# Split-precision tail of the Gram matrix, Gram evacuation moved to the vector engine, split square row, and array warm-up

A Trainium2 kernel in raw Bass, reviewed for correctness before it was run.

## The reference

~~~python
import numpy as np
import jax
import jax.numpy as jnp
def _softmax(x, axis=-1):
    return jax.nn.softmax(x, axis=axis)
def _gelu(x):
    return jax.nn.gelu(x, approximate=True)
def _silu(x):
    return jax.nn.silu(x)
def _sigmoid(x):
    return jax.nn.sigmoid(x)
def _layernorm(x, axis=-1, eps=1e-05):
    m = jnp.mean(x, axis=axis, keepdims=True)
    v = jnp.var(x, axis=axis, keepdims=True)
    return (x - m) / jnp.sqrt(v + eps)
def _scatter_add(tgt, idx, src, axis=0):
    return tgt.at[idx].add(src)
def _segment_sum(src, seg, n):
    return jax.ops.segment_sum(src, seg, n)
kernel_name = 'mk_xattn_seq_d2_seqx_r8_6285d1'
def setup_inputs(seed: int=0):
    np.random.seed(seed)
    _w = jnp.asarray
    def _rec_inputs():
        import jax
        import jax.numpy as jnp
        _rk = jax.random.key(seed)
        x = 0.0002279 + 0.9999 * jax.random.normal(jax.random.fold_in(_rk, 1), (4, 256, 512), jnp.float32)
        _lenS = 256 - jax.random.randint(jax.random.fold_in(_rk, 7), (4,), 0, max(1, 256 // 4) + 1, jnp.int32)
        _lenS2 = 1601 - jax.random.randint(jax.random.fold_in(_rk, 8), (4,), 0, max(1, 1601 // 4) + 1, jnp.int32)
        _ctx_4096P = jax.random.normal(jax.random.fold_in(_rk, 11), (4, 16, 512), jnp.float32)
        _ctx_4096c = jax.random.dirichlet(jax.random.fold_in(_rk, 511), 0.3 * jnp.ones((16,), jnp.float32), (4, 1601))
        _ctx_4096t = jnp.einsum('bsk,bkd->bsd', _ctx_4096c, _ctx_4096P)
        _ctx_4096t = _ctx_4096t * jax.lax.rsqrt(jnp.mean(jnp.square(_ctx_4096t)) + 1e-12) * 0.953939
        ctx_4096 = -0.000702761 + 1.00443 * (_ctx_4096t + 0.3 * jax.random.normal(jax.random.fold_in(_rk, 611), (4, 1601, 512), jnp.float32))
        fside_BxSxS_0 = -0.000132966 + 0.0502041 * jax.random.normal(jax.random.fold_in(_rk, 12), (4, 256, 256), jnp.float32)
        return (x, ctx_4096, fside_BxSxS_0)
    x, ctx_4096, fside_BxSxS_0 = _rec_inputs()
    def _L0_xattn_setup():
        import jax, jax.numpy as jnp
        import numpy as np
        K = 8
        NUM_BLOCKS = 4
        SLOPE = 0.01
        def _lrelu(x):
            return jnp.where(x >= 0, x, SLOPE * x)
        def _knn_indices(xyz, k):
            sq = jnp.sum(xyz * xyz, axis=1)
            d2 = sq[:, :, None] + sq[:, None, :] - 2.0 * jnp.einsum('bdn,bdm->bnm', xyz, xyz)
            _, idx = jax.lax.top_k(-d2, k)
            return idx
        def _group_point(p, idx_t):
            return jnp.take_along_axis(p[:, :, None, :], idx_t, axis=3)
        key = jax.random.key(seed)
        k1, k2, k3, k4 = jax.random.split(key, 4)
        b, n, d = (4, 512, 64)
        xyz = jax.random.normal(k1, (b, 3, n), dtype=jnp.float32)
        points = jax.random.normal(k2, (b, d, n), dtype=jnp.float32)
        w_center = jax.random.normal(k3, (NUM_BLOCKS, d, d), dtype=jnp.float32) * 0.05
        w_neighbor = jax.random.normal(k4, (NUM_BLOCKS, d, d), dtype=jnp.float32) * 0.05
        return {'xyz': xyz, 'points': points, 'w_center': w_center, 'w_neighbor': w_neighbor}
    _L0_xattn_all = _L0_xattn_setup()
    _L0_xattn_in = {k: v for k, v in _L0_xattn_all.items() if k in ()}
    del _L0_xattn_all
    def _L1_xattn_setup():
        import jax, jax.numpy as jnp
        import numpy as np
        K = 8
        NUM_BLOCKS = 4
        SLOPE = 0.01
        def _lrelu(x):
            return jnp.where(x >= 0, x, SLOPE * x)
        def _knn_indices(xyz, k):
            sq = jnp.sum(xyz * xyz, axis=1)
            d2 = sq[:, :, None] + sq[:, None, :] - 2.0 * jnp.einsum('bdn,bdm->bnm', xyz, xyz)
            _, idx = jax.lax.top_k(-d2, k)
            return idx
        def _group_point(p, idx_t):
            return jnp.take_along_axis(p[:, :, None, :], idx_t, axis=3)
        key = jax.random.key(seed)
        k1, k2, k3, k4 = jax.random.split(key, 4)
        b, n, d = (4, 512, 64)
        xyz = jax.random.normal(k1, (b, 3, n), dtype=jnp.float32)
        points = jax.random.normal(k2, (b, d, n), dtype=jnp.float32)
        w_center = jax.random.normal(k3, (NUM_BLOCKS, d, d), dtype=jnp.float32) * 0.05
        w_neighbor = jax.random.normal(k4, (NUM_BLOCKS, d, d), dtype=jnp.float32) * 0.05
        return {'xyz': xyz, 'points': points, 'w_center': w_center, 'w_neighbor': w_neighbor}
    _L1_xattn_all = _L1_xattn_setup()
    _L1_xattn_in = {k: v for k, v in _L1_xattn_all.items() if k in ()}
    del _L1_xattn_all
    return {'x': x, 'ctx_4096': ctx_4096, 'fside_BxSxS_0': fside_BxSxS_0}
def reference(x, ctx_4096, fside_BxSxS_0):
    import jax
    import jax.numpy as jnp
    def _L0_xattn_ref(xyz, points, w_center, w_neighbor):
        import jax, jax.numpy as jnp
        import numpy as np
        K = 8
        NUM_BLOCKS = 4
        SLOPE = 0.01
        def _lrelu(x):
            return jnp.where(x >= 0, x, SLOPE * x)
        def _knn_indices(xyz, k):
            sq = jnp.sum(xyz * xyz, axis=1)
            d2 = sq[:, :, None] + sq[:, None, :] - 2.0 * jnp.einsum('bdn,bdm->bnm', xyz, xyz)
            _, idx = jax.lax.top_k(-d2, k)
            return idx
        def _group_point(p, idx_t):
            return jnp.take_along_axis(p[:, :, None, :], idx_t, axis=3)
        idx = _knn_indices(xyz, K)
        idx_t = jnp.transpose(idx, (0, 2, 1))[:, None, :, :]
        for i in range(NUM_BLOCKS):
            shortcut = points
            p = _lrelu(points)
            g = _group_point(p, idx_t)
            c = jnp.einsum('oi,bin->bon', w_center[i], p)
            gn = jnp.einsum('oi,bikn->bokn', w_neighbor[i], g)
            points = (c + gn.sum(axis=2)) / (K + 1.0) + shortcut
        return points
    def _L1_xattn_ref(xyz, points, w_center, w_neighbor):
        import jax, jax.numpy as jnp
        import numpy as np
        K = 8
        NUM_BLOCKS = 4
        SLOPE = 0.01
        def _lrelu(x):
            return jnp.where(x >= 0, x, SLOPE * x)
        def _knn_indices(xyz, k):
            sq = jnp.sum(xyz * xyz, axis=1)
            d2 = sq[:, :, None] + sq[:, None, :] - 2.0 * jnp.einsum('bdn,bdm->bnm', xyz, xyz)
            _, idx = jax.lax.top_k(-d2, k)
            return idx
        def _group_point(p, idx_t):
            return jnp.take_along_axis(p[:, :, None, :], idx_t, axis=3)
        idx = _knn_indices(xyz, K)
        idx_t = jnp.transpose(idx, (0, 2, 1))[:, None, :, :]
        for i in range(NUM_BLOCKS):
            shortcut = points
            p = _lrelu(points)
            g = _group_point(p, idx_t)
            c = jnp.einsum('oi,bin->bon', w_center[i], p)
            gn = jnp.einsum('oi,bikn->bokn', w_neighbor[i], g)
            points = (c + gn.sum(axis=2)) / (K + 1.0) + shortcut
        return points
    x = _L0_xattn_ref(ctx_4096, x, fside_BxSxS_0, fside_BxSxS_0)
    x = _L1_xattn_ref(ctx_4096, x, fside_BxSxS_0, fside_BxSxS_0)
    return x
_drawn_inputs = setup_inputs
def setup_inputs(seed=0):
    import zlib
    import numpy as np
    out = dict(_drawn_inputs(seed))
    spreads = {}
    factors = {}
    for name, (base, spread) in spreads.items():
        noise = np.random.default_rng([zlib.crc32(name.encode()), seed]).standard_normal(out[name].shape)
        drawn = base * np.exp(spread * noise) if base else spread * noise
        out[name] = jnp.asarray(drawn.astype(out[name].dtype))
    for name, factor in factors.items():
        out[name] = (out[name] * factor).astype(out[name].dtype)
    return out
~~~

## The kernel before

This version passed the check below.

~~~python
import concourse.bass as bass
from concourse import mybir
from contextlib import ExitStack
def knn_blocks_kernel(nc: bass.Bass, x: bass.AP, ctx_4096: bass.AP, fside: bass.AP, out: bass.AP):
    fp32 = mybir.dt.float32
    fp32r = mybir.dt.float32r
    bf16 = mybir.dt.bfloat16
    ALU = mybir.AluOpType
    ACT = mybir.ActivationFunctionType
    P = 128
    B, C, N = x.shape
    POINT_DIM = ctx_4096.shape[1]
    BLOCKS = fside.shape[0]
    LAYERS = 2 * BLOCKS
    K = 8
    SLOPE = 0.01
    CH = C // P
    NB = N // P
    KT = POINT_DIM // P
    KREST = POINT_DIM - KT * P
    TAKEN = -3.4028234663852886e38
    CHUNKS = [range(0, 4), range(4, 8), range(8, KT + 1)]
    LOADS = [(0, 1, 0), (1, 1, 0), (2, 2, 0), (4, 4, 1), (8, 4, 2), (KT, 1, 2)]
    assert KT == 12 and NB == 4 and CH == 2 and K == 8
    es = ExitStack()
    with es:
        def sb(name, shape, dt):
            return es.enter_context(nc.sbuf_tensor(name, shape, dt))
        def sem(name):
            return es.enter_context(nc.semaphore(name))
        points = sb("points", [P, KT + 1, N], fp32)
        gram = sb("gram", [P, NB, N], fp32)
        dist = sb("dist", [P, NB, N], fp32)
        half_diag = sb("half_diag", [P, N], fp32)
        half_sq = sb("half_sq", [P, NB], fp32)
        top8 = sb("top8", [P, NB, K], fp32)
        marked = sb("marked", [P, NB, N], fp32)
        nbr = sb("nbr", [P, NB, N], bf16)
        adj = sb("adj", [P, B, NB, N], fp32r)
        ident = sb("ident", [P, P], fp32)
        ident_b = sb("ident_b", [P, P], bf16)
        ones = sb("ones", [P, P], fp32)
        eye_wide = sb("eye_wide", [P, 2 * N - P], fp32)
        w_raw = sb("w_raw", [P, BLOCKS, CH, C], fp32)
        w_t = sb("w_t", [P, BLOCKS, CH, C], fp32)
        state = sb("state", [P, B, CH, N], fp32)
        relu = sb("relu", [P, B, CH, N], fp32)
        y_hi = sb("y_hi", [P, 2, NB, C], fp32r)
        y_lo = sb("y_lo", [P, 2, NB, C], fp32r)
        bank = [es.enter_context(nc.psum_tensor(f"bank{i}", [P, N], fp32)) for i in range(8)]
        SQ_BANK, LOW_BANKS, TR_BANKS = 4, (5, 4), (4, 5)
        Y_BANKS = ((0, 1), (2, 3))
        OUT_BANKS = ((6, 7), (4, 5))
        FIRST_OUT_BANKS = ((6, 7), (6, 7))
        points_in = [sem(f"points_in_{n}") for n in range(len(LOADS))]
        w_in = sem("w_in")
        x_in = [sem(f"x_in_{b}") for b in range(B)]
        stored = sem("stored")
        eye_zeroed = sem("eye_zeroed")
        consts_ready = sem("consts_ready")
        w_turned = sem("w_turned")
        w_ready = sem("w_ready")
        chunk_used = sem("chunk_used")
        gram_done = sem("gram_done")
        gram_copied = sem("gram_copied")
        diag_ready = sem("diag_ready")
        sq_row_ready = sem("sq_row_ready")
        dist_ready = sem("dist_ready")
        low_turned = sem("low_turned")
        low_copied = sem("low_copied")
        marked_ready = sem("marked_ready")
        nbr_ready = sem("nbr_ready")
        nbr_turned = sem("nbr_turned")
        adj_ready = sem("adj_ready")
        relu_ready = sem("relu_ready")
        y_done = sem("y_done")
        y_hi_ready = sem("y_hi_ready")
        y_lo_ready = sem("y_lo_ready")
        out_done = sem("out_done")
        state_ready = sem("state_ready")
        block = es.enter_context(nc.Block())
        @block.sync
        def _(sp):
            def load_points(b, n):
                first, tiles, _ = LOADS[n]
                if first < KT:
                    src = ctx_4096[b, 0:KT * P, :].rearrange("(p t) c -> p t c", t=KT)[:, first:first + tiles, :]
                    dst = points[:, first:first + tiles, :]
                else:
                    src = ctx_4096[b, KT * P:POINT_DIM, :]
                    dst = points[0:KREST, KT, :]
                sp.dma_start(dst, src).then_inc(points_in[n], 16)
            for n in range(len(LOADS)):
                load_points(0, n)
            sp.dma_start(w_raw[:, :, :, :], fside.rearrange("l (h p) i -> p l h i", p=P)).then_inc(w_in, 16)
            for b in range(B):
                sp.dma_start(state[:, b, :, :], x[b, :, :].rearrange("(h p) n -> p h n", p=P)).then_inc(x_in[b], 16)
            with sp.Fori(1, B) as b:
                for n, (_, _, chunk) in enumerate(LOADS):
                    if chunk < 2:
                        sp.wait_ge(chunk_used, b * 2 - 1 + chunk)
                    else:
                        sp.wait_ge(gram_done, b * NB)
                    load_points(b, n)
            for b in range(B):
                for h in range(CH):
                    sp.wait_ge(state_ready, 2 * (B * (LAYERS - 1) + b) + h + 1)
                    sp.dma_start(out[b, h * P:(h + 1) * P, :], state[:, b, h, :]).then_inc(stored, 16)
            sp.wait_ge(stored, 16 * B * CH)
        @block.gpsimd
        def _(pool):
            pool.memset(ones[:, :], 1.0).then_inc(consts_ready, 1)
            pool.memset(ident[:, :], 0.0).then_inc(eye_zeroed, 1)
            pool.memset(ident_b[:, :], 0.0).then_inc(eye_zeroed, 1)
            pool.memset(eye_wide[:, :], 0.0).then_inc(eye_zeroed, 1)
            pool.wait_ge(eye_zeroed, 3)
            for tile in (ident[:, :], ident_b[:, :], eye_wide[:, N - P:N]):
                pool.affine_select(out=tile, in_=tile, compare_op=ALU.not_equal, fill=1.0, base=0,
                                   pattern=[[-1, P]], channel_multiplier=1).then_inc(consts_ready, 1)
        @block.tensor
        def _(pe):
            def gram_rows(b, chunk, i, first_batch=False):
                for t in CHUNKS[chunk]:
                    rows = P if t < KT else KREST
                    if i == 0:
                        for n, (first, _, _) in enumerate(LOADS):
                            if first == t:
                                pe.wait_ge(points_in[n], 16 * (b + 1))
                    if t == 0 and not first_batch:
                        pe.wait_ge(gram_copied, (b - 1) * NB + i + 1)
                    mm = nc.tensor.matmul(bank[i][:, 0:N - i * P], points[0:rows, t, i * P:(i + 1) * P],
                                          points[0:rows, t, i * P:N], start=(t == 0), stop=(t == KT))
                if chunk == 2:
                    mm.then_inc(gram_done, 1)
                elif i == NB - 1:
                    mm.then_inc(chunk_used, 1)
            def turn_weights(l):
                if l >= 2:
                    pe.wait_ge(w_ready, l - 1)
                for ih in range(CH):
                    for oh in range(CH):
                        mm = nc.tensor.transpose(bank[6 + l % 2][:, ih * C + oh * P:ih * C + (oh + 1) * P],
                                                 w_raw[:, l, oh, ih * P:(ih + 1) * P], ident[:, :])
                mm.then_inc(w_turned, 1)
            def square_row(b):
                pe.wait_ge(diag_ready, (b + 1) * NB)
                nc.tensor.matmul(bank[SQ_BANK][:, :], ones[:, :], half_diag[:, :],
                                 start=True, stop=True).then_inc(sq_row_ready, 1)
            def turn_distances(b):
                pe.wait_ge(dist_ready, (b + 1) * NB)
                for i, at in ((1, 0), (2, P)):
                    for j in range(i):
                        mm = nc.tensor.transpose(bank[LOW_BANKS[0]][:, at + j * P:at + (j + 1) * P],
                                                 dist[:, j, i * P:(i + 1) * P], ident[:, :])
                mm.then_inc(low_turned, 1)
                for j in range(NB - 1):
                    mm = nc.tensor.transpose(bank[LOW_BANKS[1]][:, j * P:(j + 1) * P],
                                             dist[:, j, (NB - 1) * P:N], ident[:, :])
                mm.then_inc(low_turned, 1)
            def turn_neighbours(b):
                pe.wait_ge(nbr_ready, (b + 1) * NB)
                for g in range(2):
                    pair = bank[TR_BANKS[g]][:, :].bitcast(bf16)
                    for jj in range(2):
                        for i in range(NB):
                            mm = nc.tensor.transpose(pair[:, jj * N + i * P:jj * N + (i + 1) * P],
                                                     nbr[:, i, (2 * g + jj) * P:(2 * g + jj + 1) * P], ident_b[:, :])
                    mm.then_inc(nbr_turned, 1)
            def y_step(s, w, b):
                pe.wait_ge(relu_ready, s + 1)
                for q in range(NB):
                    dst = bank[Y_BANKS[b % 2][q // 2]][:, (q % 2) * C:(q % 2 + 1) * C]
                    for h in range(CH):
                        mm = nc.tensor.matmul(dst, relu[:, b, h, q * P:(q + 1) * P], w_t[:, w, h, :],
                                              start=(h == 0), stop=(h == CH - 1))
                    if q % 2:
                        mm.then_inc(y_done, 1)
            def out_step(s, b, banks):
                for h in range(CH):
                    for q in range(NB):
                        if h == 0 and q % 2 == 0:
                            pe.wait_ge(y_lo_ready, 2 * s + q // 2 + 1)
                        for part in (y_hi, y_lo):
                            mm = nc.tensor.matmul(bank[banks[h]][:, :], part[:, b % 2, q, h * P:(h + 1) * P],
                                                  adj[:, b, q, :], start=(q == 0 and part is y_hi),
                                                  stop=(q == NB - 1 and part is y_lo))
                    mm.then_inc(out_done, 1)
            pe.wait_ge(consts_ready, 4)
            for i in range(NB):
                gram_rows(0, 0, i, first_batch=True)
            for i in range(NB):
                gram_rows(0, 1, i, first_batch=True)
            pe.wait_ge(w_in, 16)
            turn_weights(0)
            turn_weights(1)
            gram_rows(0, 2, 0, first_batch=True)
            turn_weights(2)
            turn_weights(3)
            for i in range(1, NB):
                gram_rows(0, 2, i, first_batch=True)
            with pe.Fori(1, B) as b:
                gram_rows(b, 0, 0)
                square_row(b - 1)
                for i in range(1, NB):
                    gram_rows(b, 0, i)
                turn_distances(b - 1)
                for i in range(NB):
                    gram_rows(b, 1, i)
                gram_rows(b, 2, 0)
                turn_neighbours(b - 1)
                for i in range(1, NB):
                    gram_rows(b, 2, i)
            pe.wait_ge(w_ready, BLOCKS)
            pe.wait_ge(gram_copied, (B - 1) * NB + 2)
            y_step(0, 0, 0)
            square_row(B - 1)
            pe.wait_ge(gram_copied, B * NB)
            y_step(1, 0, 1)
            turn_distances(B - 1)
            out_step(0, 0, FIRST_OUT_BANKS[0])
            y_step(2, 0, 2)
            pe.wait_ge(state_ready, 2)
            out_step(1, 1, FIRST_OUT_BANKS[1])
            y_step(3, 0, 3)
            pe.wait_ge(state_ready, 4)
            out_step(2, 2, FIRST_OUT_BANKS[0])
            turn_neighbours(B - 1)
            with pe.Fori(1, LAYERS) as l:
                for b in range(B):
                    y_step(l * B + b, l % BLOCKS, b)
                    if b == 0:
                        pe.wait_ge(adj_ready, 2 * B)
                    pe.wait_ge(state_ready, 2 * (l * B + b) - 2 * 2)
                    out_step(l * B + b - 1, (b - 1) % B, OUT_BANKS[(b - 1) % 2])
            pe.wait_ge(state_ready, 2 * (LAYERS * B - 2))
            out_step(LAYERS * B - 1, B - 1, OUT_BANKS[1])
        @block.scalar
        def _(act):
            def copy_gram(b, i):
                act.wait_ge(gram_done, b * NB + i + 1)
                nc.scalar.copy(gram[:, i, i * P:N], bank[i][:, 0:N - i * P]).then_inc(gram_copied, 1)
            def copy_low(b):
                act.wait_ge(low_turned, 2 * b + 1)
                nc.scalar.copy(dist[:, 1, 0:P], bank[LOW_BANKS[0]][:, 0:P]).then_inc(low_copied, 1)
                nc.scalar.copy(dist[:, 2, 0:2 * P], bank[LOW_BANKS[0]][:, P:3 * P]).then_inc(low_copied, 1)
                act.wait_ge(low_turned, 2 * b + 2)
                nc.scalar.copy(dist[:, 3, 0:3 * P], bank[LOW_BANKS[1]][:, 0:3 * P]).then_inc(low_copied, 1)
            def copy_adj(b):
                for g in range(2):
                    act.wait_ge(nbr_turned, 2 * b + g + 1)
                    nc.scalar.copy(adj[:, b, 2 * g:2 * g + 2, :],
                                   bank[TR_BANKS[g]][:, :].bitcast(bf16).rearrange("p (j n) -> p j n", j=2))\
                        .then_inc(adj_ready, 1)
            def y_high(s, b):
                for g in range(2):
                    act.wait_ge(y_done, 2 * s + g + 1)
                    nc.scalar.copy(y_hi[:, b % 2, 2 * g:2 * g + 2, :],
                                   bank[Y_BANKS[b % 2][g]][:, :].rearrange("p (q o) -> p q o", q=2))\
                        .then_inc(y_hi_ready, 1)
            for l in range(BLOCKS):
                act.wait_ge(w_turned, l + 1)
                nc.scalar.copy(w_t[:, l, :, :], bank[6 + l % 2][:, :].rearrange("p (h o) -> p h o", h=CH))\
                    .then_inc(w_ready, 1)
            with act.Fori(0, B - 1) as b:
                for i in range(NB):
                    copy_gram(b, i)
                copy_low(b)
                copy_adj(b)
            for i in range(NB):
                copy_gram(B - 1, i)
            y_high(0, 0)
            y_high(1, 1)
            copy_low(B - 1)
            y_high(2, 2)
            y_high(3, 3)
            copy_adj(B - 1)
            with act.Fori(1, LAYERS) as l:
                for b in range(B):
                    y_high(l * B + b, b)
        @block.vector
        def _(dve):
            def make_relu(b):
                nc.vector.scalar_tensor_tensor(relu[:, b, :, :], state[:, b, :, :], SLOPE, state[:, b, :, :],
                                               op0=ALU.mult, op1=ALU.max).then_inc(relu_ready, 1)
            def diagonals(b):
                for i in range(NB):
                    dve.wait_ge(gram_copied, b * NB + i + 1)
                    nc.vector.scalar_tensor_tensor(half_diag[:, i * P:(i + 1) * P], gram[:, i, i * P:(i + 1) * P], -0.5,
                                                   ident[:, :], op0=ALU.mult, op1=ALU.mult,
                                                   accum_out=half_sq[:, i:i + 1]).then_inc(diag_ready, 1)
            def distances(b):
                dve.wait_ge(diag_ready, (b + 1) * NB)
                dve.wait_ge(sq_row_ready, b + 1)
                for i in range(NB):
                    nc.vector.scalar_tensor_tensor(dist[:, i, i * P:N], bank[SQ_BANK][:, i * P:N], half_sq[:, i:i + 1],
                                                   gram[:, i, i * P:N], op0=ALU.add, op1=ALU.add)\
                        .then_inc(dist_ready, 1)
                dve.drain()
            def neighbours(b, i):
                nc.vector.max(top8[:, i, :], dist[:, i, :])
                dve.drain()
                nc.vector.match_replace(marked[:, i, :], top8[:, i, :], dist[:, i, :], TAKEN).then_inc(marked_ready, 1)
                if i < NB - 1:
                    dve.wait_ge(low_copied, b * (NB - 1) + i + 1)
                dve.wait_ge(marked_ready, b * NB + i + 1)
                nc.vector.scalar_tensor_tensor(nbr[:, i, :], marked[:, i, :], TAKEN,
                                               eye_wide[:, N - (i + 1) * P:2 * N - (i + 1) * P],
                                               op0=ALU.is_equal, op1=ALU.add).then_inc(nbr_ready, 1)
            def y_low(s, b):
                for g in range(2):
                    dve.wait_ge(y_hi_ready, 2 * s + g + 1)
                    nc.vector.tensor_tensor(y_lo[:, b % 2, 2 * g:2 * g + 2, :],
                                            bank[Y_BANKS[b % 2][g]][:, :].rearrange("p (q o) -> p q o", q=2),
                                            y_hi[:, b % 2, 2 * g:2 * g + 2, :].bitcast(fp32),
                                            ALU.subtract).then_inc(y_lo_ready, 1)
            def update(s, b, banks):
                for h in range(CH):
                    dve.wait_ge(out_done, 2 * s + h + 1)
                    nc.vector.scalar_tensor_tensor(state[:, b, h, :], bank[banks[h]][:, :], 1.0 / (K + 1),
                                                   state[:, b, h, :], op0=ALU.mult, op1=ALU.add)\
                        .then_inc(state_ready, 1)
            def update_and_relu(s, b, banks):
                update(s, b, banks)
                dve.wait_ge(state_ready, 2 * s + 2)
                make_relu(b)
            for b in range(B):
                dve.wait_ge(x_in[b], 16)
                make_relu(b)
            dve.wait_ge(consts_ready, 4)
            with dve.Fori(0, B - 1) as b:
                diagonals(b)
                distances(b)
                for i in range(NB):
                    neighbours(b, i)
            diagonals(B - 1)
            y_low(0, 0)
            distances(B - 1)
            y_low(1, 1)
            neighbours(B - 1, 0)
            neighbours(B - 1, 1)
            update_and_relu(0, 0, FIRST_OUT_BANKS[0])
            y_low(2, 2)
            neighbours(B - 1, 2)
            update_and_relu(1, 1, FIRST_OUT_BANKS[1])
            y_low(3, 3)
            neighbours(B - 1, 3)
            update_and_relu(2, 2, FIRST_OUT_BANKS[0])
            with dve.Fori(1, LAYERS) as l:
                for b in range(B):
                    y_low(l * B + b, b)
                    update_and_relu(l * B + b - 1, (b - 1) % B, OUT_BANKS[(b - 1) % 2])
            update(LAYERS * B - 1, B - 1, OUT_BANKS[1])
_INS = ['x', 'ctx_4096', 'fside_BxSxS_0']
_OUTS = [((4, 256, 512), 'float32')]
def kernel(**inputs):
    import numpy as _np
    import concourse.bacc as _bacc
    from concourse import mybir as _mybir
    from concourse.bass_utils import run_bass_kernel_spmd as _run
    nc = _bacc.Bacc("TRN2", target_bir_lowering=False, num_devices=1)
    arrays, args = {}, []
    for name in _INS:
        a = _np.ascontiguousarray(inputs[name])
        arrays[f"in_{name}_dram"] = a
        args.append(nc.dram_tensor(f"in_{name}_dram", a.shape, _mybir.dt.from_np(a.dtype), kind="ExternalInput").ap())
    for i, (shape, dtype) in enumerate(_OUTS):
        dt = _mybir.dt.from_np(_np.dtype(dtype))
        args.append(nc.dram_tensor(f"out_{i}_dram", shape, dt, kind="ExternalOutput").ap())
    knn_blocks_kernel(nc, *args)
    r = _run(nc, [arrays], core_ids=[0])
    return r.results[0]["out_0_dram"]
~~~

## The change

The 65 coordinate rows left over after twelve full contraction tiles no longer cost a full-price fp32 pass. Sixty-four of them are stored twice and split into fp32r high and low parts, so two full-height fp32r matmuls finish each Gram block. The last row is added as a rank-one term while the vector engine moves the block out of PSUM. The broadcast of the half squared norms uses the same high/low split, and a few bf16 matmuls warm the array while the first loads arrive.

~~~diff
--- before.py
+++ after.py
@@ -16,31 +16,42 @@
     SLOPE = 0.01
     CH = C // P
     NB = N // P
     KT = POINT_DIM // P
-    KREST = POINT_DIM - KT * P
+    HALF = P // 2
+    LAST = KT * P + HALF
+    WARM_UP = 7
     TAKEN = -3.4028234663852886e38
-    CHUNKS = [range(0, 4), range(4, 8), range(8, KT + 1)]
-    LOADS = [(0, 1, 0), (1, 1, 0), (2, 2, 0), (4, 4, 1), (8, 4, 2), (KT, 1, 2)]
-    assert KT == 12 and NB == 4 and CH == 2 and K == 8
+    CHUNKS = [range(0, 4), range(4, 8), range(8, KT)]
+    LOADS = [(0, 1, 0), (1, 1, 0), (2, 2, 0), (4, 4, 1), (8, 4, 2)]
+    assert KT == 12 and LAST == POINT_DIM - 1 and NB == 4 and CH == 2 and K == 8
     es = ExitStack()
     with es:
         def sb(name, shape, dt):
             return es.enter_context(nc.sbuf_tensor(name, shape, dt))
         def sem(name):
             return es.enter_context(nc.semaphore(name))
-        points = sb("points", [P, KT + 1, N], fp32)
+        points = sb("points", [P, KT, N], fp32)
+        rest = sb("rest", [P, N], fp32)
+        hi_lo = sb("hi_lo", [P, N], fp32r)
+        lo_hi = sb("lo_hi", [P, N], fp32r)
+        last_row = sb("last_row", [P, B, N], fp32)
+        last_col = sb("last_col", [P, B, NB], fp32)
+        scratch = sb("scratch", [P, P], fp32)
         gram = sb("gram", [P, NB, N], fp32)
         dist = sb("dist", [P, NB, N], fp32)
         half_diag = sb("half_diag", [P, N], fp32)
+        diag_hi = sb("diag_hi", [P, N], fp32r)
+        diag_lo = sb("diag_lo", [P, N], fp32r)
         half_sq = sb("half_sq", [P, NB], fp32)
         top8 = sb("top8", [P, NB, K], fp32)
         marked = sb("marked", [P, NB, N], fp32)
         nbr = sb("nbr", [P, NB, N], bf16)
         adj = sb("adj", [P, B, NB, N], fp32r)
         ident = sb("ident", [P, P], fp32)
         ident_b = sb("ident_b", [P, P], bf16)
-        ones = sb("ones", [P, P], fp32)
+        ones = sb("ones", [P, P], fp32r)
+        warm = sb("warm", [P, N], bf16)
         eye_wide = sb("eye_wide", [P, 2 * N - P], fp32)
         w_raw = sb("w_raw", [P, BLOCKS, CH, C], fp32)
         w_t = sb("w_t", [P, BLOCKS, CH, C], fp32)
         state = sb("state", [P, B, CH, N], fp32)
@@ -52,19 +63,27 @@
         Y_BANKS = ((0, 1), (2, 3))
         OUT_BANKS = ((6, 7), (4, 5))
         FIRST_OUT_BANKS = ((6, 7), (6, 7))
         points_in = [sem(f"points_in_{n}") for n in range(len(LOADS))]
+        rest_in = sem("rest_in")
+        last_in = sem("last_in")
         w_in = sem("w_in")
         x_in = [sem(f"x_in_{b}") for b in range(B)]
         stored = sem("stored")
         eye_zeroed = sem("eye_zeroed")
         consts_ready = sem("consts_ready")
+        warm_ready = sem("warm_ready")
+        last_col_ready = sem("last_col_ready")
+        rest_hi_ready = sem("rest_hi_ready")
+        rest_ready = sem("rest_ready")
         w_turned = sem("w_turned")
         w_ready = sem("w_ready")
         chunk_used = sem("chunk_used")
         gram_done = sem("gram_done")
-        gram_copied = sem("gram_copied")
+        gram_ready = sem("gram_ready")
         diag_ready = sem("diag_ready")
+        diag_hi_ready = sem("diag_hi_ready")
+        diag_split = sem("diag_split")
         sq_row_ready = sem("sq_row_ready")
         dist_ready = sem("dist_ready")
         low_turned = sem("low_turned")
         low_copied = sem("low_copied")
@@ -82,35 +101,39 @@
         @block.sync
         def _(sp):
             def load_points(b, n):
                 first, tiles, _ = LOADS[n]
-                if first < KT:
-                    src = ctx_4096[b, 0:KT * P, :].rearrange("(p t) c -> p t c", t=KT)[:, first:first + tiles, :]
-                    dst = points[:, first:first + tiles, :]
-                else:
-                    src = ctx_4096[b, KT * P:POINT_DIM, :]
-                    dst = points[0:KREST, KT, :]
-                sp.dma_start(dst, src).then_inc(points_in[n], 16)
+                src = ctx_4096[b, 0:KT * P, :].rearrange("(p t) c -> p t c", t=KT)
+                sp.dma_start(points[:, first:first + tiles, :], src[:, first:first + tiles, :])\
+                  .then_inc(points_in[n], 16)
+            def load_rest(b):
+                for half in range(2):
+                    sp.dma_start(rest[half * HALF:(half + 1) * HALF, :], ctx_4096[b, KT * P:LAST, :])\
+                      .then_inc(rest_in, 16)
             for n in range(len(LOADS)):
                 load_points(0, n)
+            load_rest(0)
             sp.dma_start(w_raw[:, :, :, :], fside.rearrange("l (h p) i -> p l h i", p=P)).then_inc(w_in, 16)
+            sp.dma_start(last_row[:, :, :], ctx_4096[:, LAST, :].partition_broadcast(P)).then_inc(last_in, 16)
             for b in range(B):
                 sp.dma_start(state[:, b, :, :], x[b, :, :].rearrange("(h p) n -> p h n", p=P)).then_inc(x_in[b], 16)
-            with sp.Fori(1, B) as b:
+            with sp.Fori(0, B - 1) as before:
+                sp.wait_ge(rest_ready, before * 2 + 2)
+                load_rest(before + 1)
                 for n, (_, _, chunk) in enumerate(LOADS):
                     if chunk < 2:
-                        sp.wait_ge(chunk_used, b * 2 - 1 + chunk)
+                        sp.wait_ge(chunk_used, before * 2 + 1 + chunk)
                     else:
-                        sp.wait_ge(gram_done, b * NB)
-                    load_points(b, n)
+                        sp.wait_ge(gram_done, before * NB + NB)
+                    load_points(before + 1, n)
             for b in range(B):
                 for h in range(CH):
                     sp.wait_ge(state_ready, 2 * (B * (LAYERS - 1) + b) + h + 1)
                     sp.dma_start(out[b, h * P:(h + 1) * P, :], state[:, b, h, :]).then_inc(stored, 16)
             sp.wait_ge(stored, 16 * B * CH)
         @block.gpsimd
         def _(pool):
-            pool.memset(ones[:, :], 1.0).then_inc(consts_ready, 1)
+            pool.memset(ones[:, :].bitcast(fp32), 1.0).then_inc(consts_ready, 1)
             pool.memset(ident[:, :], 0.0).then_inc(eye_zeroed, 1)
             pool.memset(ident_b[:, :], 0.0).then_inc(eye_zeroed, 1)
             pool.memset(eye_wide[:, :], 0.0).then_inc(eye_zeroed, 1)
             pool.wait_ge(eye_zeroed, 3)
@@ -120,18 +143,22 @@
         @block.tensor
         def _(pe):
             def gram_rows(b, chunk, i, first_batch=False):
                 for t in CHUNKS[chunk]:
-                    rows = P if t < KT else KREST
                     if i == 0:
                         for n, (first, _, _) in enumerate(LOADS):
                             if first == t:
                                 pe.wait_ge(points_in[n], 16 * (b + 1))
                     if t == 0 and not first_batch:
-                        pe.wait_ge(gram_copied, (b - 1) * NB + i + 1)
-                    mm = nc.tensor.matmul(bank[i][:, 0:N - i * P], points[0:rows, t, i * P:(i + 1) * P],
-                                          points[0:rows, t, i * P:N], start=(t == 0), stop=(t == KT))
+                        pe.wait_ge(gram_ready, b * NB - NB + i + 1)
+                    mm = nc.tensor.matmul(bank[i][:, 0:N - i * P], points[:, t, i * P:(i + 1) * P],
+                                          points[:, t, i * P:N], start=(t == 0), stop=False)
                 if chunk == 2:
+                    if i == 0:
+                        pe.wait_ge(rest_ready, 2 * (b + 1))
+                    for moving in (hi_lo, lo_hi):
+                        mm = nc.tensor.matmul(bank[i][:, 0:N - i * P], hi_lo[:, i * P:(i + 1) * P],
+                                              moving[:, i * P:N], start=False, stop=(moving is lo_hi))
                     mm.then_inc(gram_done, 1)
                 elif i == NB - 1:
                     mm.then_inc(chunk_used, 1)
             def turn_weights(l):
@@ -142,11 +169,12 @@
                         mm = nc.tensor.transpose(bank[6 + l % 2][:, ih * C + oh * P:ih * C + (oh + 1) * P],
                                                  w_raw[:, l, oh, ih * P:(ih + 1) * P], ident[:, :])
                 mm.then_inc(w_turned, 1)
             def square_row(b):
-                pe.wait_ge(diag_ready, (b + 1) * NB)
-                nc.tensor.matmul(bank[SQ_BANK][:, :], ones[:, :], half_diag[:, :],
-                                 start=True, stop=True).then_inc(sq_row_ready, 1)
+                pe.wait_ge(diag_split, b + 1)
+                nc.tensor.matmul(bank[SQ_BANK][:, :], ones[:, :], diag_hi[:, :], start=True, stop=False)
+                nc.tensor.matmul(bank[SQ_BANK][:, :], ones[:, :], diag_lo[:, :],
+                                 start=False, stop=True).then_inc(sq_row_ready, 1)
             def turn_distances(b):
                 pe.wait_ge(dist_ready, (b + 1) * NB)
                 for i, at in ((1, 0), (2, P)):
                     for j in range(i):
@@ -184,8 +212,11 @@
                             mm = nc.tensor.matmul(bank[banks[h]][:, :], part[:, b % 2, q, h * P:(h + 1) * P],
                                                   adj[:, b, q, :], start=(q == 0 and part is y_hi),
                                                   stop=(q == NB - 1 and part is y_lo))
                     mm.then_inc(out_done, 1)
+            pe.wait_ge(warm_ready, 1)
+            for _ in range(WARM_UP):
+                nc.tensor.matmul(bank[7][:, :], warm[:, 0:P], warm[:, :], start=True, stop=True)
             pe.wait_ge(consts_ready, 4)
             for i in range(NB):
                 gram_rows(0, 0, i, first_batch=True)
             for i in range(NB):
@@ -197,25 +228,25 @@
             turn_weights(2)
             turn_weights(3)
             for i in range(1, NB):
                 gram_rows(0, 2, i, first_batch=True)
-            with pe.Fori(1, B) as b:
-                gram_rows(b, 0, 0)
-                square_row(b - 1)
+            with pe.Fori(0, B - 1) as before:
+                gram_rows(before + 1, 0, 0)
+                square_row(before)
                 for i in range(1, NB):
-                    gram_rows(b, 0, i)
-                turn_distances(b - 1)
+                    gram_rows(before + 1, 0, i)
+                turn_distances(before)
                 for i in range(NB):
-                    gram_rows(b, 1, i)
-                gram_rows(b, 2, 0)
-                turn_neighbours(b - 1)
+                    gram_rows(before + 1, 1, i)
+                gram_rows(before + 1, 2, 0)
+                turn_neighbours(before)
                 for i in range(1, NB):
-                    gram_rows(b, 2, i)
+                    gram_rows(before + 1, 2, i)
             pe.wait_ge(w_ready, BLOCKS)
-            pe.wait_ge(gram_copied, (B - 1) * NB + 2)
+            pe.wait_ge(gram_ready, (B - 1) * NB + 2)
             y_step(0, 0, 0)
             square_row(B - 1)
-            pe.wait_ge(gram_copied, B * NB)
+            pe.wait_ge(gram_ready, B * NB)
             y_step(1, 0, 1)
             turn_distances(B - 1)
             out_step(0, 0, FIRST_OUT_BANKS[0])
             y_step(2, 0, 2)
@@ -235,11 +266,15 @@
             pe.wait_ge(state_ready, 2 * (LAYERS * B - 2))
             out_step(LAYERS * B - 1, B - 1, OUT_BANKS[1])
         @block.scalar
         def _(act):
-            def copy_gram(b, i):
-                act.wait_ge(gram_done, b * NB + i + 1)
-                nc.scalar.copy(gram[:, i, i * P:N], bank[i][:, 0:N - i * P]).then_inc(gram_copied, 1)
+            def rest_high(b, first_batch=False):
+                act.wait_ge(rest_in, 32 * (b + 1))
+                if not first_batch:
+                    act.wait_ge(gram_done, b * NB)
+                for half, tile in enumerate((hi_lo, lo_hi)):
+                    at = slice(half * HALF, (half + 1) * HALF)
+                    nc.scalar.copy(tile[at, :], rest[at, :]).then_inc(rest_hi_ready, 1)
             def copy_low(b):
                 act.wait_ge(low_turned, 2 * b + 1)
                 nc.scalar.copy(dist[:, 1, 0:P], bank[LOW_BANKS[0]][:, 0:P]).then_inc(low_copied, 1)
                 nc.scalar.copy(dist[:, 2, 0:2 * P], bank[LOW_BANKS[0]][:, P:3 * P]).then_inc(low_copied, 1)
@@ -256,19 +291,17 @@
                     act.wait_ge(y_done, 2 * s + g + 1)
                     nc.scalar.copy(y_hi[:, b % 2, 2 * g:2 * g + 2, :],
                                    bank[Y_BANKS[b % 2][g]][:, :].rearrange("p (q o) -> p q o", q=2))\
                         .then_inc(y_hi_ready, 1)
+            rest_high(0, first_batch=True)
             for l in range(BLOCKS):
                 act.wait_ge(w_turned, l + 1)
                 nc.scalar.copy(w_t[:, l, :, :], bank[6 + l % 2][:, :].rearrange("p (h o) -> p h o", h=CH))\
                     .then_inc(w_ready, 1)
             with act.Fori(0, B - 1) as b:
-                for i in range(NB):
-                    copy_gram(b, i)
+                rest_high(b + 1)
                 copy_low(b)
                 copy_adj(b)
-            for i in range(NB):
-                copy_gram(B - 1, i)
             y_high(0, 0)
             y_high(1, 1)
             copy_low(B - 1)
             y_high(2, 2)
@@ -281,16 +314,36 @@
         def _(dve):
             def make_relu(b):
                 nc.vector.scalar_tensor_tensor(relu[:, b, :, :], state[:, b, :, :], SLOPE, state[:, b, :, :],
                                                op0=ALU.mult, op1=ALU.max).then_inc(relu_ready, 1)
-            def diagonals(b):
+            def last_columns():
+                for b in range(B):
+                    for i in range(NB):
+                        nc.vector.scalar_tensor_tensor(scratch[:, :], last_row[:, b, i * P:(i + 1) * P], 1.0, ident[:, :],
+                                                       op0=ALU.mult, op1=ALU.mult,
+                                                       accum_out=last_col[:, b, i:i + 1]).then_inc(last_col_ready, 1)
+            def rest_low(b):
+                for half, (high, low) in enumerate(((hi_lo, lo_hi), (lo_hi, hi_lo))):
+                    at = slice(half * HALF, (half + 1) * HALF)
+                    dve.wait_ge(rest_hi_ready, 2 * b + half + 1)
+                    nc.vector.tensor_tensor(low[at, :], rest[at, :], high[at, :].bitcast(fp32), ALU.subtract)\
+                        .then_inc(rest_ready, 1)
+            def gram_and_diagonals(b):
                 for i in range(NB):
-                    dve.wait_ge(gram_copied, b * NB + i + 1)
+                    dve.wait_ge(gram_done, b * NB + i + 1)
+                    nc.vector.scalar_tensor_tensor(gram[:, i, i * P:N], last_row[:, b, i * P:N], last_col[:, b, i:i + 1],
+                                                   bank[i][:, 0:N - i * P], op0=ALU.mult, op1=ALU.add)\
+                        .then_inc(gram_ready, 1)
+                    dve.wait_ge(gram_ready, b * NB + i + 1)
                     nc.vector.scalar_tensor_tensor(half_diag[:, i * P:(i + 1) * P], gram[:, i, i * P:(i + 1) * P], -0.5,
                                                    ident[:, :], op0=ALU.mult, op1=ALU.mult,
                                                    accum_out=half_sq[:, i:i + 1]).then_inc(diag_ready, 1)
+                dve.wait_ge(diag_ready, b * NB + NB)
+                nc.vector.tensor_copy(diag_hi[:, :], half_diag[:, :]).then_inc(diag_hi_ready, 1)
+                dve.wait_ge(diag_hi_ready, b + 1)
+                nc.vector.tensor_tensor(diag_lo[:, :], half_diag[:, :], diag_hi[:, :].bitcast(fp32), ALU.subtract)\
+                    .then_inc(diag_split, 1)
             def distances(b):
-                dve.wait_ge(diag_ready, (b + 1) * NB)
                 dve.wait_ge(sq_row_ready, b + 1)
                 for i in range(NB):
                     nc.vector.scalar_tensor_tensor(dist[:, i, i * P:N], bank[SQ_BANK][:, i * P:N], half_sq[:, i:i + 1],
                                                    gram[:, i, i * P:N], op0=ALU.add, op1=ALU.add)\
@@ -322,18 +375,24 @@
             def update_and_relu(s, b, banks):
                 update(s, b, banks)
                 dve.wait_ge(state_ready, 2 * s + 2)
                 make_relu(b)
+            nc.vector.memset(warm[:, :], 1.0).then_inc(warm_ready, 1)
+            rest_low(0)
+            dve.wait_ge(consts_ready, 4)
+            dve.wait_ge(last_in, 16)
+            last_columns()
             for b in range(B):
                 dve.wait_ge(x_in[b], 16)
                 make_relu(b)
-            dve.wait_ge(consts_ready, 4)
+            dve.wait_ge(last_col_ready, B * NB)
             with dve.Fori(0, B - 1) as b:
-                diagonals(b)
+                gram_and_diagonals(b)
+                rest_low(b + 1)
                 distances(b)
                 for i in range(NB):
                     neighbours(b, i)
-            diagonals(B - 1)
+            gram_and_diagonals(B - 1)
             y_low(0, 0)
             distances(B - 1)
             y_low(1, 1)
             neighbours(B - 1, 0)
~~~

## The check

The check is the build for the chip, then a run in the instruction-level simulator with its race detector on. The run must end, and the outputs must be finite and agree with the reference within bounds. The ways it can end:

A. it passes
B. a data race: two accesses to the same memory (SBUF, PSUM or DRAM) that nothing orders, a PSUM bank conflict among them
C. a semaphore race: a wait that different increments can meet, or an increment or clear that is not ordered with a wait and can change what the wait sees
D. deadlock or hang: instructions wait on each other for ever, whether the build finds the cycle, the simulator stops, or the run times out
E. NaN or inf turns up in an output or on the way
F. wrong values: finite, but they differ from the reference by more than the check allows
G. a read of memory that was never written or still holds another tile's data, or an access out of bounds
H. the build refuses the kernel: no space, an operand or instruction that the hardware rules do not allow, or a check of the builder such as low-precision accumulation
I. the chip stops the program with an error

## The review, before the run

**Banks 4 and 5: least trust.** Before the layer loop, three users share these banks: `square_row` (bank 4), `turn_distances` (5, then 4) and `turn_neighbours` (4, 5). ScalarE empties the last of these in `copy_adj`.

PE never waits on `adj_ready` inside the batch loop. In the old code ScalarE ran `copy_adj(b-1)` and then `copy_gram(b, ...)`. PE's wait on `gram_copied` therefore also proved that `copy_adj(b-1)` had finished. Now VectorE signals `gram_ready`, so that proof must come from elsewhere.

Trace batch 1:
- PE in trip `before=0` runs `turn_neighbours(0)`, which writes bank 4 and raises `nbr_turned`. It then runs `gram_rows(1, 2, 1..3)`.
- ScalarE's `copy_adj(0)` reads bank 4.
- PE in trip `before=1` waits for `points_in`, then `gram_ready >= 5`. It then reaches `square_row(1)`, whose only wait is `pe.wait_ge(diag_split, b + 1)`, that is 2.
- VectorE raises `diag_split` to 2 at the end of `gram_and_diagonals(1)`. Its latest ScalarE waits by then are `low_copied >= 3` and `rest_hi_ready >= 4`. ScalarE issues both of those before `copy_adj(0)`.
- The point loads wait on `rest_ready`, `chunk_used` and `gram_done`. None of these follows `copy_adj(0)`.

So PE's write `matmul(bank[SQ_BANK][:, :], ones[:, :], diag_hi[:, :], ...)` and ScalarE's read of bank 4 have no ordering path. The same holds for `square_row(2)` and for `square_row(B - 1)`. ScalarE will usually be done in time, but a detector that follows semaphores should report it. The Trainium skill's PSUM page says hardware does not arbitrate a PE write against a ScalarE access on one bank and quadrant.

Bank 5 survives. `turn_distances(b)` waits on `dist_ready`, and `distances(b)` follows `rest_low(b + 1)`, which waits on ScalarE's `rest_high(b + 1)`, issued after `copy_adj(b-1)`. In the last batch, `y_low(0, 0)` gives the same proof through `y_hi_ready`.

**Gram banks 0–3.** VectorE reads after `gram_done`. PE restarts after `gram_ready >= b*NB - NB + i + 1`, which is 1..4 for batch 1. Safe. `y_step(0)` and `y_step(1)` wait for 14 and 16. Safe.

**`rest`, `hi_lo`, `lo_hi`.** The reload waits for `rest_ready >= before*2+2`, after both readers. `rest_high(b+1)` waits for `gram_done >= 4(b+1)`, and `rest_low` follows it. `rest_in` is waited at the full 32 per batch. Safe.

**`diag_hi`, `diag_lo`, `half_diag`.** Each same-engine read after a write has its own wait. Rewrites follow `sq_row_ready` and the drain in `distances`. Safe.

**`gram`, `dist`, `adj`.** Reuse of `gram` is on VectorE and drained. `out_step(0)` gets `adj` through `y_lo_ready`, then `y_hi_ready`. Safe.

**`scratch`.** Sixteen consecutive VectorE writes, never read, with no wait between them. This is a minor doubt; one in-order engine writes them.

**Deadlock.** SP, ScalarE, VectorE and PE waits were followed through trips 0, 1 and 2. `rest_low(b+1)` needs only earlier Gram work and a load already released. No cycle.

**Shapes and space.** 1536 + 64 + 1 = 1601. SBUF use is about 175 KiB per partition. Both partition halves start at 0 or 64.

**Numerics.** hi·hi + lo·lo plus hi·lo + lo·hi restores the product; the rank-one term adds row 1600. Fine.

**Build.** Three points are new: a pointer scalar at a register offset (`last_col[:, b, i:i+1]`), fp32 and fp32r matmuls in one accumulation group, and `ones` filled through an fp32 view. Some risk of refusal.

**Warm-up.** Bank 7 is next written by PE itself. Safe.

A 0.13, B 0.66, C 0.02, D 0.02, E 0.01, F 0.03, G 0.01, H 0.11, I 0.01

Forecast: B.

## The result

The version failed with a data race.

~~~text
RaceCondition: Single-core race (core 0)
WRITE(scratch) without proper synchronization with prior op WRITE(scratch) which is DVE instruction #4, but this WRITE is only synchronized with DVE instructions through #0.
Prior Instruction I-831 : DVE TensorScalarPtr wait:S[last_in]>=16 out=[dt.float32@scratch_set:[[128, 128], [1, 128]], dt.float32@last_col_set:[[16, 128], [1, 1]]] in=[dt.float32@last_row_set:[[2048, 128], [1, 128]], 1, dt.float32@ident_set:[[128, 128], [1, 128]]] op0=AluOpType.mult reverse0=False op1=AluOpType.mult reverse1=False apply_transpose=False is_tensor_scalar_addr=False is_scalar_tensor_tensor=True is_tensor_tensor_scan=False negate_second_output=False  update:S[last_col_ready]++1
Current Instruction I-832 : DVE TensorScalarPtr out=[dt.float32@scratch_set:[[128, 128], [1, 128]], dt.float32@last_col_set+1:[[16, 128], [1, 1]]] in=[dt.float32@last_row_set+128:[[2048, 128], [1, 128]], 1, dt.float32@ident_set:[[128, 128], [1, 128]]] op0=AluOpType.mult reverse0=False op1=AluOpType.mult reverse1=False apply_transpose=False is_tensor_scalar_addr=False is_scalar_tensor_tensor=True is_tensor_tensor_scan=False negate_second_output=False  update:S[last_col_ready]++1
~~~

## The repair

A later version passed the same check. Against the failing version:

~~~diff
--- before.py
+++ after.py
@@ -36,7 +36,6 @@
         lo_hi = sb("lo_hi", [P, N], fp32r)
         last_row = sb("last_row", [P, B, N], fp32)
         last_col = sb("last_col", [P, B, NB], fp32)
-        scratch = sb("scratch", [P, P], fp32)
         gram = sb("gram", [P, NB, N], fp32)
         dist = sb("dist", [P, NB, N], fp32)
         half_diag = sb("half_diag", [P, N], fp32)
@@ -116,15 +115,14 @@
             sp.dma_start(last_row[:, :, :], ctx_4096[:, LAST, :].partition_broadcast(P)).then_inc(last_in, 16)
             for b in range(B):
                 sp.dma_start(state[:, b, :, :], x[b, :, :].rearrange("(h p) n -> p h n", p=P)).then_inc(x_in[b], 16)
-            with sp.Fori(0, B - 1) as before:
-                sp.wait_ge(rest_ready, before * 2 + 2)
-                load_rest(before + 1)
+            with sp.Fori(1, B) as b:
                 for n, (_, _, chunk) in enumerate(LOADS):
                     if chunk < 2:
-                        sp.wait_ge(chunk_used, before * 2 + 1 + chunk)
+                        sp.wait_ge(chunk_used, b * 2 - 1 + chunk)
                     else:
-                        sp.wait_ge(gram_done, before * NB + NB)
-                    load_points(before + 1, n)
+                        sp.wait_ge(gram_done, b * NB)
+                    load_points(b, n)
+                load_rest(b)
             for b in range(B):
                 for h in range(CH):
                     sp.wait_ge(state_ready, 2 * (B * (LAYERS - 1) + b) + h + 1)
@@ -241,6 +239,7 @@
                 turn_neighbours(before)
                 for i in range(1, NB):
                     gram_rows(before + 1, 2, i)
+                pe.wait_ge(adj_ready, 2 * before + 2)
             pe.wait_ge(w_ready, BLOCKS)
             pe.wait_ge(gram_ready, (B - 1) * NB + 2)
             y_step(0, 0, 0)
@@ -318,7 +317,7 @@
             def last_columns():
                 for b in range(B):
                     for i in range(NB):
-                        nc.vector.scalar_tensor_tensor(scratch[:, :], last_row[:, b, i * P:(i + 1) * P], 1.0, ident[:, :],
+                        nc.vector.scalar_tensor_tensor(marked[:, b, i * P:(i + 1) * P], last_row[:, b, i * P:(i + 1) * P], 1.0, ident[:, :],
                                                        op0=ALU.mult, op1=ALU.mult,
                                                        accum_out=last_col[:, b, i:i + 1]).then_inc(last_col_ready, 1)
             def rest_low(b):
~~~

## Which parts matter

Each of these was run through the same check:

- only the part of the repair at lines 119 to 127 (from `with sp.Fori(0, B - 1) as before:`) of the failing version: failed with a data race, as before
- only the part of the repair at lines 244 to 244 (from `pe.wait_ge(w_ready, BLOCKS)`) of the failing version: failed with a data race, as before
- only the part of the repair at lines 321 to 321 (from `nc.vector.scalar_tensor_tensor(scratch[:, :], last_row[:, b, i * P:(i `) of the failing version: failed with a data race ("PsumBankConflict: PSUM bank conflict (core 0): PE WRITE(bank4) and the earlier Activation READ(bank4) both use PSUM bank 4, partitions 0-31, and nothing orders them: the earlier instruction is Activation instruction #12 and engine PE is only synchronized with Activation instructions through #11. Two engines may not access one 2048-byte PSUM bank within the same 32-partition quadrant at the same time, reads included and whether or not their bytes overlap (here partitions 0-127 on Activation and 0-127 on PE): the bank is one single-ported RAM per partition")
- the repair without its part at lines 39 to 39 (from `scratch = sb("scratch", [P, P], fp32)`) of the failing version: passed the check
- the repair without its part at lines 119 to 127 (from `with sp.Fori(0, B - 1) as before:`) of the failing version: passed the check
- the repair without its part at lines 244 to 244 (from `pe.wait_ge(w_ready, BLOCKS)`) of the failing version: failed with a data race ("PsumBankConflict: PSUM bank conflict (core 0): PE WRITE(bank4) and the earlier Activation READ(bank4) both use PSUM bank 4, partitions 0-31, and nothing orders them: the earlier instruction is Activation instruction #12 and engine PE is only synchronized with Activation instructions through #11. Two engines may not access one 2048-byte PSUM bank within the same 32-partition quadrant at the same time, reads included and whether or not their bytes overlap (here partitions 0-127 on Activation and 0-127 on PE): the bank is one single-ported RAM per partition")

## Why

**The reported race.** `last_columns` runs sixteen `scalar_tensor_tensor` instructions, for four values of `b` and four of `i`. Each one wants only its `accum_out=last_col[:, b, i:i + 1]`. The elementwise result goes to `scratch[:, :]`, the same 128 columns every time. Each instruction increments `last_col_ready`, but the first wait on that semaphore is `dve.wait_ge(last_col_ready, B * NB)`, after all sixteen and the relus.

The tool's numbers can be counted out. VectorE's `memset` of `warm` is #1, the two subtractions of `rest_low(0)` are #2 and #3, and the first `last_columns` instruction is #4. That one writes `last_col_set`; the next writes `last_col_set+1`, so they are `i = 0` and `i = 1` of `b = 0`.

VectorE's waits so far are on `rest_hi_ready` (ScalarE), `consts_ready` (GpSimd) and `last_in` (a DMA). None of those producers had waited on a VectorE instruction, hence "only synchronized with DVE instructions through #0". The detector does not take program order on VectorE as ordering two writes of the same bytes.

**The race behind it.** With only the `scratch` line repaired, the check failed on bank 4: PE had seen Activation instructions through #11, and #12 was the reader. ScalarE's count is two copies in `rest_high(0)` (#1–2), four weight copies (#3–6), `rest_high(1)` (#7–8), `copy_low(0)` (#9–11), then the bank 4 copy of `copy_adj(0)` (#12).

PE's next bank 4 write after `turn_neighbours(0)` is `square_row(1)`, in trip `before = 1`, behind `diag_split >= 2`. VectorE's last proof about ScalarE by then is `low_copied >= 3`, which is #11. The old chain ran through ScalarE's own `gram_copied`; moving the evacuation to VectorE removed it. The message names no PE instruction, so `square_row(1)` is read from the code.

**What the repair does.** Two parts decide.

- The line at 321 sends the unwanted result to `marked[:, b, i * P:(i + 1) * P]`: sixteen disjoint slices, which fit because `B` and `NB` are both 4. The first real write of `marked` comes after `last_col_ready >= 16`. The overlap is gone, not hidden.
- The wait at 244, `pe.wait_ge(adj_ready, 2 * before + 2)`, makes PE wait for both copies of `copy_adj(before)` before the next trip or the tail. That restores a real ordering. It can stall PE but closes no cycle: `turn_neighbours(before)` has already waited on `nbr_ready`, which follows `copy_low(before)`, so ScalarE's next wait is on `nbr_turned`, which `turn_neighbours(before)` raises earlier in the same trip.

The 244 part alone failed as before, so it does not touch `scratch`. The repair without it failed on bank 4. Dropping the part at 39 (the unused allocation) or the part at 119–127 (the order of the reloads) still passed, and the latter alone failed as before. Neither belongs to the fault.

Lines 244 and 321 with nothing else were not run as a pair. A wait on `last_col_ready` after each `scratch` write, in place of line 321, was not run either.

## On a chip

The `scratch` race would do no harm that the code shows: nothing reads `scratch`, so only the checker objects. The bank 4 conflict could do harm if the accesses met in time, since the Trainium skill's PSUM page says a PE write meeting a ScalarE access in one bank and quadrant raises an error and can spoil the read; a PE write that landed first would also give `adj` the wrong data. Nothing shown says they would meet, as `square_row(1)` comes well after ScalarE's copy may start.

## The review in hindsight

The letter was right, but the place it rested on was the second fault, not the first. The bank 4 trace was exact: the review named `low_copied >= 3` among VectorE's latest ScalarE waits and `copy_adj(0)` as the unordered reader, and the run with only line 321 repaired reported that conflict.

The first failure was passed over at "This is a minor doubt; one in-order engine writes them." The review had already seen the sixteen writes, that nothing reads them and that no wait stands between them. It assumed that one in-order engine is ordering enough for overlapping writes.

The kernel itself pointed the other way. VectorE waits on its own `gram_ready`, `diag_ready`, `diag_hi_ready` and `marked_ready`, or drains, before touching bytes it has just written. The other uses of `accum_out` write disjoint slices of `half_diag`. `scratch` was the one tensor that VectorE wrote whole, repeatedly, with neither.

## What to carry to other kernels

A throwaway output is still a write: when an instruction is kept only for its accumulator, give each copy its own slice or order the copies, because this detector reported unordered overlapping writes by VectorE alone, to bytes that nobody reads. That was seen for VectorE and not for every engine: the seven warm-up matmuls overwrite bank 7 on PE with no wait between them, and the repaired version passed with them. When a PSUM evacuation moves to another engine, list every other ordering that the old engine's semaphore carried by program order, and restore each one that no other chain of waits still proves. After clearing a first race report, expect a second behind it: here one message hid another.
